# Second layer: bias rows moved into two 32-row groups for the PE bias matmul, and the block-diagonal loads split between the SP and ACT queues

A Trainium2 kernel in raw Bass, reviewed for correctness before it was run.

## The reference

~~~python
import numpy as np
import jax
import jax.numpy as jnp
def _softmax(x, axis=-1):
    return jax.nn.softmax(x, axis=axis)
def _gelu(x):
    return jax.nn.gelu(x, approximate=True)
def _silu(x):
    return jax.nn.silu(x)
def _sigmoid(x):
    return jax.nn.sigmoid(x)
def _layernorm(x, axis=-1, eps=1e-05):
    m = jnp.mean(x, axis=axis, keepdims=True)
    v = jnp.var(x, axis=axis, keepdims=True)
    return (x - m) / jnp.sqrt(v + eps)
def _scatter_add(tgt, idx, src, axis=0):
    return tgt.at[idx].add(src)
def _segment_sum(src, seg, n):
    return jax.ops.segment_sum(src, seg, n)
kernel_name = 'mk_conv_preact_d2_conv_nhwc128_r4_c935c3'
def setup_inputs(seed: int=0):
    np.random.seed(seed)
    _w = jnp.asarray
    def _rec_inputs():
        import jax
        import jax.numpy as jnp
        _gk = jax.random.key(seed)
        x = -0.000125 + 0.9999 * jax.random.normal(jax.random.fold_in(_gk, 1), (16, 32, 32, 32), jnp.float32)
        return x
    x = _rec_inputs()
    def _L0_conv_setup():
        import jax, jax.numpy as jnp
        import numpy as np
        N, L, D = (16, 32, 32)
        H, C = (8, 16)
        EPS = 1e-05
        key = jax.random.key(seed)
        ks = jax.random.split(key, 10)
        s = 0.02
        return {'z': jax.random.normal(ks[0], (N, L, L, D), dtype=jnp.float32), 'ln_w': jnp.ones((D,), jnp.float32), 'ln_b': jnp.zeros((D,), jnp.float32), 'Wq': jax.random.normal(ks[1], (D, H * C), jnp.float32) * s, 'Wk': jax.random.normal(ks[2], (D, H * C), jnp.float32) * s, 'Wv': jax.random.normal(ks[3], (D, H * C), jnp.float32) * s, 'Wg': jax.random.normal(ks[4], (D, H * C), jnp.float32) * s, 'bg': jnp.zeros((H * C,), jnp.float32), 'Wo': jax.random.normal(ks[5], (H * C, D), jnp.float32) * s, 'bo': jnp.zeros((D,), jnp.float32)}
    _L0_conv_all = _L0_conv_setup()
    _L0_conv_in = {k: v for k, v in _L0_conv_all.items() if k in ('ln_w', 'ln_b', 'Wq', 'Wk', 'Wv', 'Wg', 'bg', 'Wo', 'bo')}
    del _L0_conv_all
    def _L1_conv_setup():
        import jax, jax.numpy as jnp
        import numpy as np
        EPS = 1e-05
        AXIS = 1
        def _sparse_norm(x, alpha, beta):
            m = jnp.mean(x)
            v = jnp.var(x)
            nv = jax.lax.stop_gradient((x - m) * jax.lax.rsqrt(v + EPS))
            return alpha * nv + beta
        def _lin(x, W, b):
            return jnp.einsum('bijc,oc->bijo', x, W) + b
        key = jax.random.key(seed)
        ks = jax.random.split(key, 8)
        L, Cin, Cd = (128, 32, 32)
        g = 1.0 / np.sqrt(2.0)
        std_proj = g * np.sqrt(2.0 / (Cin + Cd))
        std_gate = np.sqrt(2.0 / (Cin + Cd))
        def w(k, o, i, s):
            return (jax.random.normal(k, (o, i), jnp.float32) * s).astype(jnp.float32)
        return {'z': jax.random.normal(ks[0], (1, L, L, Cin), jnp.float32), 'alpha_in': jnp.ones((1,), jnp.float32), 'beta_in': jnp.zeros((1,), jnp.float32), 'W_la': w(ks[1], Cd, Cin, std_proj), 'b_la': jnp.zeros((Cd,), jnp.float32), 'W_ga': w(ks[2], Cd, Cin, std_gate), 'b_ga': jnp.zeros((Cd,), jnp.float32), 'W_lb': w(ks[3], Cd, Cin, std_proj), 'b_lb': jnp.zeros((Cd,), jnp.float32), 'W_gb': w(ks[4], Cd, Cin, std_gate), 'b_gb': jnp.zeros((Cd,), jnp.float32), 'alpha_o': jnp.ones((1,), jnp.float32), 'beta_o': jnp.zeros((1,), jnp.float32), 'W_go': w(ks[5], Cin, Cin, std_gate), 'b_go': jnp.zeros((Cin,), jnp.float32), 'W_lo': w(ks[6], Cin, Cd, std_proj), 'b_lo': jnp.zeros((Cin,), jnp.float32)}
    _L1_conv_all = _L1_conv_setup()
    _L1_conv_in = {k: v for k, v in _L1_conv_all.items() if k in ('alpha_in', 'beta_in', 'W_la', 'b_la', 'W_ga', 'b_ga', 'W_lb', 'b_lb', 'W_gb', 'b_gb', 'alpha_o', 'beta_o', 'W_go', 'b_go', 'W_lo', 'b_lo')}
    del _L1_conv_all
    return {'x': x, 'L0_conv_ln_w': _L0_conv_in['ln_w'], 'L0_conv_ln_b': _L0_conv_in['ln_b'], 'L0_conv_Wq': _L0_conv_in['Wq'], 'L0_conv_Wk': _L0_conv_in['Wk'], 'L0_conv_Wv': _L0_conv_in['Wv'], 'L0_conv_Wg': _L0_conv_in['Wg'], 'L0_conv_bg': _L0_conv_in['bg'], 'L0_conv_Wo': _L0_conv_in['Wo'], 'L0_conv_bo': _L0_conv_in['bo'], 'L1_conv_alpha_in': _L1_conv_in['alpha_in'], 'L1_conv_beta_in': _L1_conv_in['beta_in'], 'L1_conv_W_la': _L1_conv_in['W_la'], 'L1_conv_b_la': _L1_conv_in['b_la'], 'L1_conv_W_ga': _L1_conv_in['W_ga'], 'L1_conv_b_ga': _L1_conv_in['b_ga'], 'L1_conv_W_lb': _L1_conv_in['W_lb'], 'L1_conv_b_lb': _L1_conv_in['b_lb'], 'L1_conv_W_gb': _L1_conv_in['W_gb'], 'L1_conv_b_gb': _L1_conv_in['b_gb'], 'L1_conv_alpha_o': _L1_conv_in['alpha_o'], 'L1_conv_beta_o': _L1_conv_in['beta_o'], 'L1_conv_W_go': _L1_conv_in['W_go'], 'L1_conv_b_go': _L1_conv_in['b_go'], 'L1_conv_W_lo': _L1_conv_in['W_lo'], 'L1_conv_b_lo': _L1_conv_in['b_lo']}
def reference(x, L0_conv_ln_w, L0_conv_ln_b, L0_conv_Wq, L0_conv_Wk, L0_conv_Wv, L0_conv_Wg, L0_conv_bg, L0_conv_Wo, L0_conv_bo, L1_conv_alpha_in, L1_conv_beta_in, L1_conv_W_la, L1_conv_b_la, L1_conv_W_ga, L1_conv_b_ga, L1_conv_W_lb, L1_conv_b_lb, L1_conv_W_gb, L1_conv_b_gb, L1_conv_alpha_o, L1_conv_beta_o, L1_conv_W_go, L1_conv_b_go, L1_conv_W_lo, L1_conv_b_lo):
    import jax
    import jax.numpy as jnp
    def _L0_conv_ref(z, ln_w, ln_b, Wq, Wk, Wv, Wg, bg, Wo, bo):
        import jax, jax.numpy as jnp
        import numpy as np
        N, L, D = (16, 32, 32)
        H, C = (8, 16)
        EPS = 1e-05
        n, l, _, d = z.shape
        mu = jnp.mean(z, axis=-1, keepdims=True)
        var = jnp.var(z, axis=-1, keepdims=True)
        zn = (z - mu) * jax.lax.rsqrt(var + EPS) * ln_w + ln_b
        q = (zn @ Wq).reshape(n, l, l, H, C)
        k = (zn @ Wk).reshape(n, l, l, H, C)
        v = (zn @ Wv).reshape(n, l, l, H, C)
        g = jax.nn.sigmoid(zn @ Wg + bg).reshape(n, l, l, H, C)
        att = jnp.einsum('iabhc,jabhc->ijabh', q, k) * (1.0 / np.sqrt(C))
        att = jax.nn.softmax(att, axis=1)
        o = jnp.einsum('ijabh,jabhc->iabhc', att, v) * g
        out = o.reshape(n, l, l, H * C) @ Wo + bo
        return out
    def _L1_conv_ref(z, alpha_in, beta_in, W_la, b_la, W_ga, b_ga, W_lb, b_lb, W_gb, b_gb, alpha_o, beta_o, W_go, b_go, W_lo, b_lo):
        import jax, jax.numpy as jnp
        import numpy as np
        EPS = 1e-05
        AXIS = 1
        def _sparse_norm(x, alpha, beta):
            m = jnp.mean(x)
            v = jnp.var(x)
            nv = jax.lax.stop_gradient((x - m) * jax.lax.rsqrt(v + EPS))
            return alpha * nv + beta
        def _lin(x, W, b):
            return jnp.einsum('bijc,oc->bijo', x, W) + b
        zn = _sparse_norm(z, alpha_in, beta_in)
        a = jax.nn.sigmoid(_lin(zn, W_ga, b_ga)) * _lin(zn, W_la, b_la)
        b = jax.nn.sigmoid(_lin(zn, W_gb, b_gb)) * _lin(zn, W_lb, b_lb)
        if AXIS == 1:
            k = jnp.einsum('bitc,bjtc->bijc', a, b)
        else:
            k = jnp.einsum('btic,btjc->bijc', a, b)
        kn = _sparse_norm(k, alpha_o, beta_o)
        return jax.nn.sigmoid(_lin(zn, W_go, b_go)) * _lin(kn, W_lo, b_lo)
    def _gn(v, G=32, eps=1e-05):
        B_, H_, W_, C_ = v.shape
        g = v.reshape(B_, H_, W_, G, C_ // G)
        m = jnp.mean(g, axis=(1, 2, 4), keepdims=True)
        s = jnp.var(g, axis=(1, 2, 4), keepdims=True)
        return ((g - m) / jnp.sqrt(s + eps)).reshape(v.shape)
    def _ln_c(v, eps=1e-06):
        m = jnp.mean(v, axis=-1, keepdims=True)
        s = jnp.var(v, axis=-1, keepdims=True)
        return (v - m) / jnp.sqrt(s + eps)
    def _ln_t(v, eps=1e-05):
        m = jnp.mean(v, axis=-1, keepdims=True)
        s = jnp.var(v, axis=-1, keepdims=True)
        return (v - m) / jnp.sqrt(s + eps)
    def _to_tokens(v):
        B_, H_, W_, C_ = v.shape
        return v.reshape(B_, H_ * W_, C_)
    def _from_tokens(t, like):
        return t.reshape(like.shape)
    x = x + _L0_conv_ref(_gn(x), L0_conv_ln_w, L0_conv_ln_b, L0_conv_Wq, L0_conv_Wk, L0_conv_Wv, L0_conv_Wg, L0_conv_bg, L0_conv_Wo, L0_conv_bo)
    x = x + _L1_conv_ref(_gn(x), L1_conv_alpha_in, L1_conv_beta_in, L1_conv_W_la, L1_conv_b_la, L1_conv_W_ga, L1_conv_b_ga, L1_conv_W_lb, L1_conv_b_lb, L1_conv_W_gb, L1_conv_b_gb, L1_conv_alpha_o, L1_conv_beta_o, L1_conv_W_go, L1_conv_b_go, L1_conv_W_lo, L1_conv_b_lo)
    return x
_drawn_inputs = setup_inputs
def setup_inputs(seed=0):
    import zlib
    import numpy as np
    out = dict(_drawn_inputs(seed))
    spreads = {'L0_conv_ln_w': (1.0, 0.6),
     'L0_conv_ln_b': (0.0, 0.8),
     'L0_conv_bg': (0.0, 0.8),
     'L0_conv_bo': (0.0, 0.1),
     'L1_conv_b_la': (0.0, 0.324),
     'L1_conv_b_ga': (0.0, 0.649),
     'L1_conv_b_lb': (0.0, 0.293),
     'L1_conv_b_gb': (0.0, 0.487),
     'L1_conv_b_go': (0.0, 0.471),
     'L1_conv_b_lo': (0.0, 0.3)}
    factors = {'L0_conv_Wq': 8.0,
     'L0_conv_Wk': 8.0,
     'L0_conv_Wv': 8.0,
     'L0_conv_Wg': 8.0,
     'L0_conv_Wo': 8.0}
    for name, (base, spread) in spreads.items():
        noise = np.random.default_rng([zlib.crc32(name.encode()), seed]).standard_normal(out[name].shape)
        drawn = base * np.exp(spread * noise) if base else spread * noise
        out[name] = jnp.asarray(drawn.astype(out[name].dtype))
    for name, factor in factors.items():
        out[name] = (out[name] * factor).astype(out[name].dtype)
    return out
~~~

## The kernel before

This version passed the check below.

Parts that the change does not touch are left out, as marked.

~~~python
import concourse.bass as bass
from concourse import mybir
from contextlib import ExitStack
f32 = mybir.dt.float32
f16 = mybir.dt.float16
bf16 = mybir.dt.bfloat16
ACT = mybir.ActivationFunctionType
ALU = mybir.AluOpType
AX = mybir.AxisListType
N, L, D, H, C = 16, 32, 32, 8, 16
A2, A4 = 4, 8
SB = 4
NS = L // SB
QS = SB * A4
COLS = QS * N
HP = H // 2
EPS = 1e-5
HI, LO = 0, 1
def build(nc, x, ln_w, ln_b, Wq, Wk, Wv, Wg, bg, Wo, bo, al_in, be_in, W_la, b_la, W_ga, b_ga,
          W_lb, b_lb, W_gb, b_gb, al_o, be_o, W_go, b_go, W_lo, b_lo, out):
    ctx = ExitStack()
    with ctx:
        def sb(name, shape, dt=f32):
            return ctx.enter_context(nc.sbuf_tensor(name, shape, dt))
        sem_names = {}
        def sem(name):
            s = ctx.enter_context(nc.semaphore(name))
# ... lines 28 to 37 left out
        Z = sb("Z", [128, 2, A4, 2, A2, D, SB], f16)
        t_sb = sb("t_sb", [128, 2, QS, H, N], f16)
        S_sb = sb("S_sb", [128, QS, A2, N])
        PP = sb("PP", [128, 2, QS, 128], f16)
        P2 = PP[:, 0].rearrange("p q (k m) -> p q k m", k=2)
        PT = PP[:, 1]
# ... lines 44 to 76 left out
        gn_sh = sb("gn_sh", [128, D])
        scrap = sb("scrap", [128, 1])
        minus_half = sb("minus_half", [128, D])
        ln_inv = sb("ln_inv", [128, A2 * SB])
        ln_mu = sb("ln_mu", [128, 2, A2 * SB])
        ln_var = sb("ln_var", [128, 2, A2 * SB])
        ln_ve = sb("ln_ve", [128, 2, A2 * SB])
        ln_rs = sb("ln_rs", [128, 2, A2 * SB])
        st1 = sb("st1", [128, 2, NS, N])
        w1_in = sb("w1_in", [128, A2, D])
        w2_in = sb("w2_in", [64, A2, D])
        w12_f = sb("w12_f", [128, 192])
        W1_p = sb("W1_p", [128, 2, 2, 2, D, 2], f16)
        Wgo_bd = sb("Wgo_bd", [128, 2, A2, D], f16)
        Wlo_bd = sb("Wlo_bd", [128, A2, D])
        b1_in = sb("b1_in", [128, 2, 2, D])
        b1_r = sb("b1_r", [128, 2, 2, 2, D])
        b1_s = sb("b1_s", [128, 3, 2, 2, D], bf16)
        B1 = sb("B1", [128, 2, 2, D, A2], bf16)
        ones_bf = sb("ones_bf", [128, 128], bf16)
        ones_col = sb("ones_col", [128, 1])
        col = sb("col", [128, 17])
        g2 = sb("g2", [128, 12, N])
        ksum = sb("ksum", [128, 2, 8])
        ksum2 = sb("ksum2", [128, 2])
        (Bgo, Blo, Ain, Bin, Aout, Bout, V, RV, KR, KS, KT, CV, T0, BGH, RW, BOH, BLH) = range(17)
        gn_sq = th[:, :, :, :].rearrange("p k h c -> p (k h c)").rearrange("p (e m) -> p e m", e=A2)
        gn_x = [S_sb[:, 16 * k:16 * k + 16].rearrange("p q a n -> p (q a n)") for k in (0, 1)]
        z1 = [t_sb[:, k].rearrange("p q h i -> p (q h i)").rearrange("p (a n b) -> p a n b", a=A4, n=N)
              for k in (HI, LO)]
        z1f = [v.rearrange("p (f n b) -> p f n b", f=A4, n=4)
               for v in (zc[:, :, :, :, :].rearrange("p k a b d -> p (k a b d)"), sq[:, :])]
        a_buf = [u_sb[:, 2 * k:2 * k + 2].rearrange("p h q i -> p (h q i)")
                 .rearrange("p (c i) -> p c i", c=D) for k in (0, 1)]
        b_buf = [u_sb[:, 4 + 2 * k:6 + 2 * k].rearrange("p h q i -> p (h q i)")
                 .rearrange("p (c i) -> p c i", c=D) for k in (0, 1)]
        x_perm = u_sb[:, :, :, :].rearrange("p h q i -> p (h q i)").rearrange("p (b e d) -> p b e d", b=L, e=A2)
        bbd = [PP[:, :, :, :].rearrange("p k q m -> p (k q m)").bitcast(f32)
               .rearrange("p (n c j) -> p n c j", n=4, j=L), x_tok[:, :, :, :].rearrange("p a b c -> p (a b c)").rearrange("p (n c j) -> p n c j", n=4, j=L)]
        gt = [S_sb[:, 4 * k:4 * k + 4].rearrange("p q a n -> p (q a n)")
              .rearrange("p (m c a) -> p m (c a)", a=A2, m=2) for k in range(6)]
        bank_p = lambda i: PS[(0, 1, 2, 5, 6, 7)[i % 6]]
        x1_nfb = xT[:, :].rearrange("p (b n f) -> p b n f", f=A4, n=N)
        k_sb = og[:, :, :].rearrange("p h c -> p (h c)")
# ... lines 121 to 133 left out
        zn_dram = nc.dram_tensor("zn_dram", [N, A4, NS, 2, A2, D * SB], f16, kind="Internal").ap()
        k_dram = nc.dram_tensor("k_dram", [D, A4, A2, N * L], f32, kind="Internal").ap()
        PS = [ctx.enter_context(nc.psum_tensor(f"PS{i}", [128, 512], f32)) for i in range(8)]
# ... lines 137 to 141 left out
        bank_w = PS[7]
        x_in = [sem(f"x_in{i}") for i in range(A2)]
        wts_in = sem("wts_in")
        wts2_in = sem("wts2_in")
        zeros_w = sem("zeros_w")
        zeros_z = sem("zeros_z")
        sq_ok = sem("sq_ok")
        sqred = sem("sqred")
        gn_ok = sem("gn_ok")
        x_sum = sem("x_sum")
        rsq = sem("rsq")
        rsq_k = sem("rsq_k")
        gn_mm = sem("gn_mm")
        wT_mm = sem("wT_mm")
        wprep = sem("wprep")
        wprep_a = sem("wprep_a")
        zeros_w2 = sem("zeros_w2")
        wprep2 = sem("wprep2")
        xp_ok = sem("xp_ok")
        xT_mm = sem("xT_mm")
        xT_ok = sem("xT_ok")
        ln_v0 = sem("ln_v0")
        ln_0 = sem("ln_0")
        ln_f = sem("ln_f")
        ln_z = sem("ln_z")
        ln_v = sem("ln_v")
        ln_q = sem("ln_q")
        ln_a = sem("ln_a")
        zn_st = [sem("zn_st0"), sem("zn_st1")]
        Z_ld = [sem("Z_ld0"), sem("Z_ld1")]
        zbd_ld = sem("zbd_ld")
        zT_mm = sem("zT_mm")
        zT_ok = sem("zT_ok")
        t_mm = sem("t_mm")
        t_hi = sem("t_hi")
        t_lo = sem("t_lo")
        g_mm = sem("g_mm")
# ... lines 179 to 199 left out
        g2_mm = sem("g2_mm")
        bbd_z = sem("bbd_z")
        z1_m = [sem("z1_m0"), sem("z1_m1")]
        z1_h = sem("z1_h")
# ... lines 204 to 206 left out
        pj_th = sem("pj_th")
        pj_ok = sem("pj_ok")
        bbd_ld = [sem("bbd_ld0"), sem("bbd_ld1")]
        k_mm = sem("k_mm")
        k_cp = sem("k_cp")
        k_sq = sem("k_sq")
# ... lines 213 to 230 left out
        LOOPS = (NS - 4) // 2
        LO_ORDER = (0, 1, 2, 3, 6, 7, 4, 5)
        FIN_ORDER = (0, 2, 1, 4, 3, 5, 7, 6)
        PE_X1 = (0, 1, 3, 6)
        ADD_ORDER = tuple(i for i in FIN_ORDER if i not in PE_X1)
        FIN_BANK = (5, 3, 0, 4, 1, 7, 6, 2)
        ACT_OUT = (0, 1, 2, 3, 5)
        NZ_MASKS, NZ_Z = 15, 3
        WTS, WTS2 = 16 * 9, 16 * 16
        def bcast(ap, axis, n):
            v = ap.unsqueeze(axis)
            return v.to_broadcast([n if i == axis else s for i, s in enumerate(v.shape)])
        edb = lambda z: z.rearrange("p e b d -> p e d b")
        def wait_zn(engine, j):
            if j == 0:
                engine.wait_ge(ln_0, LZ0)
            else:
                engine.wait_ge(ln_z, LZ * j)
        block = ctx.enter_context(nc.Block())
        x_src = x.rearrange("n (f e) b c -> (n f) e (b c)", e=A2)
        out_dst = out.rearrange("n (f e) b c -> (n f) e (b c)", e=A2)
        def sp_store(sp, j, par):
            wait_zn(sp, j)
            sp.dma_start(zn_dram.rearrange("n f s k e m -> (n f) s (k e m)")[:, bass.ds(j, 1)],
                         zn_tok[:, par].rearrange("p k e d b -> p (k e d b)").unsqueeze(1)).then_inc(zn_st[par], 16)
        def sp_period(sp, j, par, half, last=False):
            sp.wait_ge(zT_ok, j + 1)
            if j == 1:
                sp.wait_ge(s_mm, 4)
            for e in range(A2):
                rows = slice(D * e, D * e + D)
                sp.dma_start(zbd[rows, e], znT[rows]).then_inc(zbd_ld, 16)
            if not last:
                sp_store(sp, j + 1, 1 - par)
            else:
                sp.wait_ge(u_mm, 8 * (j - 1))
            sp.wait_ge(zn_st[par], 16 * (half + 1))
            for copy in range(2):
                for e in range(A2):
                    r0 = 64 * copy + N * e
                    sp.dma_start(Z[r0:r0 + N, par, :, :, e].rearrange("p f k d b -> p f k (d b)"),
                                 zn_dram[:, :, bass.ds(j, 1), :, e].rearrange("n f s k m -> n (f s) k m")
                                 ).then_inc(Z_ld[par], 16)
        def k_store(engine, g):
            engine.wait_ge(k_cp, 2 * g + 2)
            src = k_sb.rearrange("p (s c m) -> p s c m", s=2, c=8)[:, g % 2]
            dst = k_dram[:, :, :, 128 * g:128 * g + 128]
            engine.dma_start(dst.rearrange("(c8 c4) f e m -> c4 (f e) c8 m", c4=4)
                             .rearrange("c4 i c8 m -> (c4 i) c8 m"), src).then_inc(k_st[g % 2], 16)
        def k_load(engine, g):
            engine.wait_ge(k_st[g % 2], 16 * (g // 2 + 1))
            for e in range(A2):
                engine.dma_start(kT.rearrange("p (f m) -> p f m", f=A4)[D * e:D * e + D, :, 128 * g:128 * g + 128],
                                 k_dram[:, :, e, 128 * g:128 * g + 128]).then_inc(kT_ld[g], 16)
        @block.sync
        def _(sp):
            for e in range(A2):
                sp.dma_start(x_tok[:, e].rearrange("p b d -> p (b d)"), x_src[:, e]).then_inc(x_in[e], 16)
            for k, w in enumerate((Wq, Wk)):
                sp.dma_start(wq_in[:, k], w).then_inc(wts_in, 16)
            sp.dma_start(wg_in[:, :, :].rearrange("p h c -> p (h c)"),
                         Wg.unsqueeze(0).to_broadcast([A2, D, H * C])).then_inc(wts_in, 16)
# ... lines 293 to 300 left out
                sp.dma_start(w1_in[D * m:D * m + D], w.unsqueeze(1).to_broadcast([D, A2, D])).then_inc(wts2_in, 16)
            for m, w in enumerate((W_go, W_lo)):
                sp.dma_start(w2_in[D * m:D * m + D], w.unsqueeze(1).to_broadcast([D, A2, D])).then_inc(wts2_in, 16)
            sp.wait_ge(zeros_w, 1)
            for m, b in enumerate((b_ga, b_gb, b_la, b_lb)):
                sp.dma_start(b1_in[0:65:32, m // 2, m % 2], b.partition_broadcast(3)).then_inc(wts2_in, 16)
            for k, b in ((Bgo, b_go), (Blo, b_lo)):
                sp.dma_start(col[:, k:k + 1], b.unsqueeze(0).to_broadcast([A2, D]).unsqueeze(2)).then_inc(wts2_in, 16)
            for k, v in ((Ain, al_in), (Bin, be_in), (Aout, al_o), (Bout, be_o)):
                sp.dma_start(col[:, k:k + 1], v.partition_broadcast(128)).then_inc(wts2_in, 16)
            sp.wait_ge(zeros_z, NZ_MASKS + NZ_Z)
            sp_store(sp, 0, 0)
            for j in range(3):
                sp_period(sp, j, j % 2, j // 2)
            for it in range(LOOPS):
                for i in range(2):
                    sp_period(sp, 2 * it + 3 + i, 1 - i, it + 1 + i)
            sp_period(sp, NS - 1, 1, NS // 2 - 1, last=True)
            def bbd_load(g):
                sp.wait_ge(pj_ok, 16 * (g + 1))
                if g == 0:
                    sp.wait_ge(bbd_z, 2)
                if g >= 2:
                    sp.wait_ge(k_mm, 2 * (g - 1))
                for n in range(4):
                    rows = slice(L * n, L * n + L)
                    sp.dma_start(bbd[g % 2][rows, n].rearrange("p c j -> p (c j)"),
                                 b_buf[g % 2][rows].rearrange("p c j -> p (c j)")).then_inc(bbd_ld[g % 2], 16)
            bbd_load(0)
            bbd_load(1)
            k_store(sp, 0)
            k_load(sp, 0)
            bbd_load(2)
            k_store(sp, 1)
            k_load(sp, 1)
            k_store(sp, 2)
            k_load(sp, 2)
            for i in range(0, NS, 2):
                sp.wait_ge(x2_cp[0], len([m for m in ACT_OUT if m < i + 2]))
                if i >= 4:
                    sp.wait_ge(x2_cp[1], i + 2 - len([m for m in ACT_OUT if m < i + 2]))
                sp.dma_start(out_dst[:, :, SB * D * i:SB * D * (i + 2)],
                             out_tok[:, :, SB * i:SB * (i + 2)].rearrange("p e b d -> p e (b d)")).then_inc(out_st, 16)
            sp.wait_ge(out_st, 16 * (NS // 2))
        def pool_ln_front(pool, j, par):
            z = zc[:, par].rearrange("p e b d -> p e (b d)").rearrange("p e (b d) -> p e b d", d=D)
            if j >= 2:
                wait_zn(pool, j - 2)
            nc.gpsimd.tensor_tensor(z, x_tok[:, :, bass.ds(j * SB, SB), :],
                                    bcast(bcast(gn_r[:, :], 1, SB), 1, A2), ALU.mult).then_inc(ln_f, 1)
            pool.wait_ge(ln_f, LF * (j - 1) + 1)
            zf = zc[:, par].rearrange("p e b d -> p (e b) d")
            nc.gpsimd.tensor_tensor(zf, zf, bcast(gn_sh[:, :], 1, A2 * SB), ALU.add).then_inc(ln_f, 1)
        def pool_ln_rstd(pool, j, par):
            pool.wait_ge(ln_v, LV * (j + 1))
            nc.gpsimd.tensor_tensor(ln_rs[:, par], ln_ve[:, par], minus_half[:, 0:A2 * SB], ALU.pow).then_inc(ln_z, 1)
        def pool_ln_scale(pool, j, par):
            zf = zc[:, par].rearrange("p e b d -> p (e b) d")
            pool.wait_ge(ln_z, LZ * (j - 1) + 1)
            nc.gpsimd.tensor_tensor(zf, zf, bcast(ln_rs[:, par], 2, D), ALU.mult).then_inc(ln_z, 1)
            pool.wait_ge(ln_z, LZ * (j - 1) + 2)
            nc.gpsimd.tensor_tensor(zf, zf, bcast(w_bc[:, :], 1, A2 * SB), ALU.mult).then_inc(ln_z, 1)
            pool.wait_ge(ln_z, LZ * (j - 1) + 3)
            nc.gpsimd.tensor_tensor(zf, zf, bcast(b_bc[:, :], 1, A2 * SB), ALU.add).then_inc(ln_z, 1)
        def pool_ln_low(pool, j, par):
            pool.wait_ge(ln_a, j + 1)
            nc.gpsimd.tensor_tensor(zn_tok[:, par, LO], edb(zc[:, par]), zn_tok[:, par, HI], ALU.subtract).then_inc(ln_z, 1)
        def pool_norm(pool, m, ks):
            pool.wait_ge(p_rec, 2 * m + ks[0] // 2 + 1)
            for k in ks:
                P = S_sb[:, 8 * k:8 * k + 8].rearrange("p q a n -> p (q a) n")
                nc.gpsimd.tensor_tensor(P, P, bcast(rden[:, 32 * k:32 * k + 32], 2, N), ALU.mult).then_inc(p_nrm, 1)
        def p_low(engine, ops, m, ks):
            for k in ks:
                P = S_sb[:, 8 * k:8 * k + 8].rearrange("p q a n -> p q (a n)")
                engine.wait_ge(p_hi, 4 * m + k + 1)
                ops.tensor_tensor(P2[:, 8 * k:8 * k + 8, LO], P, P2[:, 8 * k:8 * k + 8, HI],
                                  ALU.subtract).then_inc(p_lo, 1)
# ... lines 379 to 382 left out
        def pool_period(pool, j, par, tail=True, stats=True):
            LN = j + 1 < NS
            own = tail and not (j == 1)
            if LN:
                pool_ln_rstd(pool, j + 1, 1 - par)
# ... lines 388 to 400 left out
            if j + 3 < NS:
                pool_ln_front(pool, j + 3, 1 - par)
        def z1_norm(engine, ops, g, done):
            for n in range(4 * g, 4 * g + 4):
                ops.tensor_scalar(z1f[g % 2][:, :, n % 4], xT[:, :].rearrange("p (b n f) -> p f b n", f=A4, n=N)[:, :, :, n],
                                  g2[:, 10, n:n + 1], g2[:, 11, n:n + 1], ALU.mult, ALU.add).then_inc(done, 1)
        def z1_low(engine, ops, g, done):
            halves = 2 if g == 0 else 1
            for k in range(halves):
                fs = slice(A4 // halves * k, A4 // halves * (k + 1))
                engine.wait_ge(z1_h, g + k + 1 + (g > 0))
                ops.tensor_tensor(z1[LO][:, fs, 4 * g:4 * g + 4], z1f[g % 2][:, fs], z1[HI][:, fs, 4 * g:4 * g + 4],
                                  ALU.subtract).then_inc(done, 1)
        def pool_clear2():
# ... lines 415 to 418 left out
            zeros(Wlo_bd[:, :, :].rearrange("p e d -> p (e d)"))
            nc.gpsimd.memset(ones_bf[:, :], 1.0)
            nc.gpsimd.memset(ones_col[:, :], 1.0)
            nc.gpsimd.memset(allsum[:, 0], 1.0 / (A2 * N * D))
            nc.gpsimd.memset(allsum[:, 1], 1.0 / (N * L * L * D)).then_inc(zeros_w2, 1)
        @block.gpsimd
        def _(pool):
# ... lines 426 to 456 left out
            for k in range(2):
                nc.gpsimd.memset(Z[:, k].rearrange("p f k e d b -> p (f k e d b)").bitcast(f32), 0.0).then_inc(zeros_z, 1)
            pool.wait_ge(gn_ok, 9)
            pool.wait_ge(wts_in, WTS)
            pool_ln_front(pool, 1, 1)
            pool_clear2()
            pool_ln_front(pool, 2, 0)
            for j in range(3):
                pool_period(pool, j, j % 2, tail=j >= 1, stats=False)
            for it in range(LOOPS):
                for i in range(2):
                    pool_period(pool, 2 * it + 3 + i, 1 - i)
            for j in range(NS - 1, NS + 2):
                pool_period(pool, j, j % 2, tail=j <= NS)
            nc.gpsimd.memset(bbd[1].rearrange("p n c j -> p (n c j)"), 0.0).then_inc(bbd_z, 1)
            pool.wait_ge(bbd_z, 1)
            for r in range(3):
                pool.wait_ge(wprep2, WPREP2 - 3 + r)
                row = slice(32 * r, 32 * r + 1)
                nc.gpsimd.tensor_copy(B1[row, :, :, :, :].rearrange("p k m d e -> p (k m d) e"),
                                      bcast(b1_s[row, r].rearrange("p k m d -> p (k m d)"), 2, A2)).then_inc(wprep2, 1)
            pool.wait_ge(wprep2, WPREP2)
            pool.wait_ge(u_mm, 8 * NS)
            nc.gpsimd.memset(bbd[0].rearrange("p n c j -> p (n c j)"), 0.0).then_inc(bbd_z, 1)
            pool.wait_ge(g2_ok, 15)
            z1_norm(pool, nc.gpsimd, 1, z1_m[1])
            pool.wait_ge(z1_l[0], 2)
            z1_norm(pool, nc.gpsimd, 2, z1_m[1])
            pool.wait_ge(z1_l[0], 3)
            z1_norm(pool, nc.gpsimd, 3, z1_m[1])
            z1_low(pool, nc.gpsimd, 2, z1_l[1])
            z1_low(pool, nc.gpsimd, 3, z1_l[1])
            pool.wait_ge(k_ok, 3)
            nc.gpsimd.tensor_tensor(col[:, KR:KR + 1], col[:, RV:RV + 1], minus_half[:, 0:1], ALU.pow).then_inc(rsq_k, 1)
            for i in ADD_ORDER:
                pool.wait_ge(lo_g, FIN_ORDER.index(i) + 1)
                nc.gpsimd.tensor_tensor(fin(x2, i), fin(x2, i), fin(xT, i), ALU.add).then_inc(x2_ok, 1)
        def act_ln_square(act, j, par):
            act.wait_ge(ln_v, LV * j + 2)
# ... lines 496 to 512 left out
        def act_weights(act):
# ... lines 514 to 518 left out
            nc.scalar.copy(w12_f[:, 128:192], PS[6][:, 128:192]).then_inc(wprep_a, 1)
        def act_period(act, j, par, half, tail=True, B=True, A=True, LN=True):
            s, m = j - 2, j - 1
            early = j < 2
# ... lines 523 to 610 left out
        def _(act):
# ... lines 612 to 632 left out
            for g in range(A2):
                rows = slice(D * g, D * g + D)
                nc.scalar.mul(A_bd[rows, HI, :, g], PS[1][rows, 0:256].rearrange("p (h d) -> p h d", h=H),
                              0.25).then_inc(wprep_a, 1)
# ... lines 637 to 659 left out
            def z1_high(g):
                if g == 0:
                    act.wait_ge(z1_m[0], 4)
                else:
                    act.wait_ge(z1_m[1], 4 * g)
                halves = 2 if g == 0 else 1
                for k in range(halves):
                    fs = slice(A4 // halves * k, A4 // halves * (k + 1))
                    nc.scalar.copy(z1[HI][:, fs, 4 * g:4 * g + 4], z1f[g % 2][:, fs]).then_inc(z1_h, 1)
            z1_high(0)
            def gates(g):
                for f in range(A4):
                    if A4 * g + f in (2, 6, 13):
                        z1_high((2, 6, 13).index(A4 * g + f) + 1)
                    i = A4 * g + f
                    act.wait_ge(pj_mm, i + 1)
                    if i >= 6:
                        act.wait_ge(pj_ok, 2 * (i - 5))
                    nc.scalar.activation(gt[i % 6].rearrange("p m x -> p (m x)"), bank_p(i)[:, 0:256],
                                         ACT.Tanh, scale=0.5).then_inc(pj_th, 1)
            def k_copy(i):
                g, h = divmod(i, 2)
                if i == 0:
                    act.wait_ge(z1_l[1], 2)
                act.wait_ge(k_mm, i + 1)
                if g >= 2:
                    act.wait_ge(k_st[g % 2], 16)
                if g < 3:
                    dst = k_sb.rearrange("p (s c m) -> p s c m", s=2, c=8)[:, g % 2, 4 * h:4 * h + 4]
                    dst, src = dst.rearrange("p c m -> p (c m)"), PS[3 + h][:, :]
                else:
                    act.wait_ge(k_sq, i - 1)
                    dst = k_last.rearrange("p (i c) -> p i c", c=D)[:, :, 16 * h:16 * h + 16]
                    src = PS[5 + h][:, :].rearrange("p (i c) -> p i c", c=16)
                nc.scalar.activation(dst, src, ACT.Identity, accum_out=ksum[:, 0, i:i + 1]).then_inc(k_cp, 1)
                nc.scalar.activation(sq[:, 512 * h:512 * h + 512], PS[(5 if g == 3 else 3) + h][:, :], ACT.Square,
                                     accum_out=ksum[:, 1, i:i + 1]).then_inc(k_sq, 1)
            def k_copies(g):
                for h in range(2):
# ... lines 699 to 780 left out
        def dve_period(dve, j, par, tail=True, B=True, A=True, stats=True):
# ... lines 782 to 826 left out
            for k in range(4 if A else 0):
                S = bank_s(k)[:, :].rearrange("p (r n) -> p r n", n=N)
# ... lines 829 to 833 left out
                nc.vector.tensor_tensor(S_sb[:, 8 * k:8 * k + 8].rearrange("p q a n -> p (q a) n"), S,
                                        bcast(nmax[:, k % 2], 2, N), ALU.subtract).then_inc(s_sub, 1)
                if k == 1 and stats:
                    dve_stats_sq(dve, s - 1)
# ... lines 838 to 844 left out
        def dve_weights2(dve):
            dve.wait_ge(zeros_w2, 1)
            dve.wait_ge(wprep_a, 9)
            for g in range(A2):
                rows = slice(D * g, D * g + D)
                for kind in range(2):
                    nc.vector.tensor_copy(W1_p[rows, HI, kind, :, :, g % 2].rearrange("p m d -> p (m d)"),
                                          w12_f[rows, 64 * kind:64 * kind + 64]).then_inc(wprep2, 1)
                nc.vector.tensor_copy(Wgo_bd[rows, HI, g], w12_f[rows, 128:160]).then_inc(wprep2, 1)
                nc.vector.tensor_copy(Wlo_bd[rows, g], w12_f[rows, 160:192]).then_inc(wprep2, 1)
            dve.wait_ge(wprep2, 16)
            for g in range(A2):
                rows = slice(D * g, D * g + D)
                for kind in range(2):
                    nc.vector.tensor_tensor(W1_p[rows, LO, kind, :, :, g % 2].rearrange("p m d -> p (m d)"),
                                            w12_f[rows, 64 * kind:64 * kind + 64],
                                            W1_p[rows, HI, kind, :, :, g % 2].rearrange("p m d -> p (m d)"),
                                            ALU.subtract).then_inc(wprep2, 1)
                nc.vector.tensor_tensor(Wgo_bd[rows, LO, g], w12_f[rows, 128:160], Wgo_bd[rows, HI, g],
                                        ALU.subtract).then_inc(wprep2, 1)
        def dve_biases2(dve):
            dve.wait_ge(wts2_in, WTS2)
            nc.vector.tensor_scalar(b1_in[:, 1], b1_in[:, 1], 0.5, None, ALU.mult).then_inc(wprep2, 1)
            n = 16 + 12 + 1
            rest = b1_in[:, :, :, :]
            for r in range(3):
                dve.wait_ge(wprep2, n)
                nc.vector.tensor_copy(b1_s[:, r], rest).then_inc(wprep2, 1)
                n += 1
                dve.wait_ge(wprep2, n)
                if r < 2:
                    nc.vector.tensor_tensor(b1_r[:, r], rest, b1_s[:, r], ALU.subtract).then_inc(wprep2, 1)
                    n += 1
                    rest = b1_r[:, r]
# ... lines 879 to 882 left out
        def _(dve):
# ... lines 884 to 900 left out
            dve.wait_ge(wT_mm, 1)
            nc.vector.tensor_copy(wqT[:, :, :], bcast(PS[4][:, 0:D], 1, A2)).then_inc(wprep, 1)
            nc.vector.tensor_copy(wkT[:, :], PS[4][:, D:2 * D]).then_inc(wprep, 1)
            dve.wait_ge(gn_mm, 1)
# ... lines 905 to 919 left out
            dve.wait_ge(gn_ok, 9)
            nc.vector.tensor_tensor(zf, zf, bcast(gn_sh[:, :], 1, A2 * SB), ALU.add).then_inc(ln_0, 1)
            dve_ln_centre(dve, 0, 0)
            dve.wait_ge(wprep, 1)
            dve.wait_ge(zeros_z, NZ_MASKS)
            nc.vector.tensor_tensor(wqTm, bcast(wqT[:, :, :].rearrange("p e d -> p (e d)"), 1, H),
                                    bcast(headmask[:, :], 2, 128), ALU.mult).then_inc(wprep, 1)
            dve_ln_rstd(dve, 0, 0)
            dve.wait_ge(ln_v, LV)
            nc.vector.reciprocal(ln_inv[:, :], ln_ve[:, 0]).then_inc(ln_v0, 1)
            dve.wait_ge(ln_0, 3)
            for n, by in ((4, bcast(ln_rs[:, 0], 2, D)), (5, bcast(w_bc[:, :], 1, A2 * SB))):
                nc.vector.tensor_tensor(zf, zf, by, ALU.mult).then_inc(ln_0, 1)
                dve.wait_ge(ln_0, n)
            nc.vector.tensor_tensor(zf, zf, bcast(b_bc[:, :], 1, A2 * SB), ALU.add).then_inc(ln_0, 1)
            dve.wait_ge(ln_a, 1)
            nc.vector.tensor_tensor(zn_tok[:, 0, LO], edb(zc[:, 0]), zn_tok[:, 0, HI], ALU.subtract).then_inc(ln_0, 1)
# ... lines 937 to 990 left out
            for i in range(4 * A4):
                g, f = divmod(i, A4)
                if f == 0 and g >= 2:
                    dve.wait_ge(k_mm, 2 * (g - 1))
                    dve.wait_ge(bbd_ld[g % 2], 64 * (g // 2))
                dve.wait_ge(pj_th, i + 1)
                lin = bank_p(i)[:, 256:512].rearrange("p (m c a) -> p m c a", a=A2, m=2)
                for m, dst in ((0, a_buf), (1, b_buf)):
                    nc.vector.scalar_tensor_tensor(out=dst[g % 2][:, :, A2 * f:A2 * f + A2],
                                                   in0=gt[i % 6][:, m].rearrange("p (c a) -> p c a", a=A2),
                                                   scalar=1.0, in1=lin[:, m], op0=ALU.add,
                                                   op1=ALU.mult).then_inc(pj_ok, 1)
                if i == 2:
                    z1_low(dve, nc.vector, 1, z1_l[0])
            def kstep(n, ins):
                ins.then_inc(k_ok, 1)
                dve.wait_ge(k_ok, n)
            def lo_evict(ns):
                for n in ns:
                    dve.wait_ge(lo_mm, n + 1)
# ... lines 1011 to 1037 left out
            for i in (4, 6, 7):
                dve.wait_ge(x2_mm, i + 1)
                nc.vector.tensor_copy(out_tok[:, :, SB * i:SB * i + SB].rearrange("p e b d -> p b e d"),
                                      PS[FIN_BANK[i]][:, :].rearrange("p (b e d) -> p b e d", b=SB, e=A2)
                                      ).then_inc(x2_cp[1], 1)
        def mm(o, l, r, start=True, stop=True):
            return nc.tensor.matmul(o, l, r, start=start, stop=stop)
        def split_mm(o, wt, mv):
# ... lines 1046 to 1136 left out
        def pe_out(pe, s):
# ... lines 1138 to 1141 left out
            last.then_inc(w_mm, 1)
        def pe_period(pe, j, par, half, B=True, A=True):
            s, m = j - 2, j - 1
            if not B:
# ... lines 1146 to 1183 left out
        def _(pe):
# ... lines 1185 to 1189 left out
            pe.wait_ge(gn_ok, 4)
            mm(PS[0][:, 0:2 * D], seqsum[:, :], gn_sum[:, :, :].rearrange("p k d -> p (k d)")).then_inc(gn_mm, 1)
            pe.wait_ge(xp_ok, A2)
            for i in range(NS):
# ... lines 1194 to 1201 left out
                if i == 4:
                    pe.wait_ge(wprep, 3)
                    for h in range(H):
                        last = mm(PS[1][:, D * h:D * h + D], wqTm[:, h], wkT[:, :])
                    last.then_inc(wT_mm, 1)
            pe.wait_ge(wts2_in, WTS2)
            nc.tensor.transpose(PS[6][:, 0:128], w1_in[:, :, :].rearrange("p g d -> p (g d)"),
                                ident[:, :]).then_inc(wT_mm, 1)
            nc.tensor.transpose(PS[6][:, 128:192], w2_in[:, :, :].rearrange("p g d -> p (g d)"),
                                ident[0:64, 0:64]).then_inc(wT_mm, 1)
            pe.wait_ge(xT_ok, NS)
            pe.wait_ge(wprep, 7)
            for j in range(3):
                pe_period(pe, j, j % 2, 0, B=j == 2)
            for it in range(LOOPS):
                for i in range(2):
                    pe_period(pe, 2 * it + 3 + i, 1 - i, it + i)
            for j in range(NS - 1, NS + 2):
                pe_period(pe, j, j % 2, j // 2 - 1, A=j < NS)
            pe.wait_ge(wprep2, WPREP2)
            pe.wait_ge(g2_ok, 1)
            mm(PS[0][:, 0:2 * N], chsum[:, :], g2[:, 0:2].rearrange("p k n -> p (k n)")).then_inc(g2_mm, 1)
            pe.wait_ge(g2_ok, 8)
            mm(PS[1][:, 0:1], allsum[:, 0], col[:, V:V + 1]).then_inc(g2_mm, 1)
            mm(PS[7][:, 0:1], Wlo_bd[:, :, :].rearrange("p e d -> p (e d)"), ones_col[:, :]).then_inc(g2_mm, 1)
            pe.wait_ge(g2_ok, 10)
            def bias1(i):
                if i >= 6:
                    pe.wait_ge(pj_ok, 2 * (i - 5))
                elif i == 5:
                    pe.wait_ge(g2_ok, 16)
                mm(bank_p(i)[:, :], ones_bf[:, :], B1[:, :, :, :, :].rearrange("p k m d e -> p (k m d e)"), True, False)
            def tile1(i, r, w, z, stop):
                g, f = divmod(i, A4)
                rows = slice(64 * r, 64 * r + 64)
                return mm(bank_p(i)[:, :].rearrange("p (x e) -> p x e", e=A2)[:, :, 2 * r:2 * r + 2],
                          z1[z][rows, f, 4 * g:4 * g + 4].rearrange("p n b -> p (n b)"),
                          W1_p[rows, w].rearrange("p k m d e -> p (k m d) e"), False, stop)
            def project(g):
                for i in range(A4 * g, A4 * g + A4, 2):
                    f = i % A4
                    for phase in range(2):
                        for w, z in ((HI, HI), (LO, HI), (HI, LO)):
                            if phase == 0 and w == HI and f in (0, 4):
                                if z == HI:
                                    pe.wait_ge(z1_h, 1 + f // 4 if g == 0 else g + 2)
                                else:
                                    pe.wait_ge(z1_l[g // 2], (1 + f // 4, 3, 1, 2)[g])
                            for k in range(2):
                                last = tile1(i + k, k ^ phase, w, z, phase == 1 and z == LO)
                                if z == LO:
                                    last.then_inc((pj_ph, pj_mm)[phase], 1)
                        if phase == 0 and i + 2 < 4 * A4:
                            bias1(i + 2)
                            bias1(i + 3)
                        if phase == 0:
                            pe.wait_ge(pj_ph, i + 2)
            def triangle(g):
                pe.wait_ge(bbd_ld[g % 2], 64 * (g // 2 + 1))
                for h in range(2):
                    i = 2 * g + h
                    if i >= 2:
                        pe.wait_ge(k_sq, i - 1)
                    for c in range(16 * h, 16 * h + 16):
                        c8, c4 = divmod(c, 4)
                        last = mm(PS[3 + i % 2][L * c4:L * c4 + L, 128 * (c8 % 4):128 * (c8 % 4) + 128],
                                  a_buf[g % 2][:, c], bbd[g % 2][:, :, c])
                    last.then_inc(k_mm, 1)
            bias1(0)
            bias1(1)
# ... lines 1272 to 1278 left out
            def out_gates(js):
                for j in js:
                    if j < 2:
                        pe.wait_ge(pj_ok, 62 + 2 * j)
                    else:
                        pe.wait_ge(go_th, j - 1)
                    split_mm(PS[j % 2][:, :], [Wgo_bd[:, p].rearrange("p e d -> p (e d)") for p in (HI, LO)],
                             [z1_u(p, j) for p in (HI, LO)]
                             ).then_inc(go_mm, 1)
            def lo(ns):
                for n in ns:
                    u = LO_ORDER[n]
                    if n == 0:
                        pe.wait_ge(pj_ok, 60)
                    if n >= 2:
                        pe.wait_ge(lo_ev, n - 1)
                    if u < 6:
                        pe.wait_ge(kT_ld[u // 2], 64)
                    else:
                        pe.wait_ge(k3_ok, 2)
                    mm(bank_lo(n)[:, :], Wlo_bd[:, :, :].rearrange("p e d -> p (e d)"), kT_u(u)).then_inc(lo_mm, 1)
            def triangle_last(h):
                pe.wait_ge(pj_ok, 64)
                for c in range(16 * h, 16 * h + 16):
                    for n in range(4):
                        rows = slice(L * n, L * n + L)
                        last = mm(PS[5 + h][rows, :].rearrange("p (i c) -> p i c", c=16)[:, :, c % 16],
                                  b_buf[1][rows, c], a_buf[1][rows, c])
                last.then_inc(k_mm, 1)
            def transpose_last():
                pe.wait_ge(k_cp, 8)
# ... lines 1310 to 1328 left out
            pe.wait_ge(k_sq, 8)
            mm(PS[6][:, 0:16], allsum[:, 1], ksum[:, :, :].rearrange("p k i -> p (k i)")).then_inc(ks_mm, 1)
            out_gates((4, 5))
            fin_bank_x1(0)
# ... lines 1333 to 1354 left out
_INS = ["x", "L0_conv_ln_w", "L0_conv_ln_b", "L0_conv_Wq", "L0_conv_Wk", "L0_conv_Wv", "L0_conv_Wg", "L0_conv_bg",
# ... lines 1356 to 1358 left out
def kernel(**inputs):
# ... lines 1360 to 1364 left out
    for name in _INS:
        a = _np.ascontiguousarray(inputs[name])
        arrays[f"in_{name}"] = a
        args.append(nc.dram_tensor(f"in_{name}", a.shape, mybir.dt.from_np(a.dtype), kind="ExternalInput").ap())
    out = nc.dram_tensor("out_x", (N, L, L, D), f32, kind="ExternalOutput").ap()
# ... lines 1370 to 1373 left out
~~~

## The change

The bias matmul that opens each projection bank now contracts over 32 rows instead of 128. It alternates between row groups 0 and 64, so that neighbouring tiles can overlap on the PE array. Pool expands the three bf16 bias parts into a one-partition staging tile, `b1_x`, from which both row groups of `B1` are to be filled, with `b1_ld` telling the PE when they are ready. The four block loads of each `bbd` group are shared, two on SP and two on ACT, to shorten the wait before each triangle product.

~~~diff
--- before.py
+++ after.py
@@ -91,8 +91,9 @@
         Wlo_bd = sb("Wlo_bd", [128, A2, D])
         b1_in = sb("b1_in", [128, 2, 2, D])
         b1_r = sb("b1_r", [128, 2, 2, 2, D])
         b1_s = sb("b1_s", [128, 3, 2, 2, D], bf16)
+        b1_x = sb("b1_x", [1, 3, 2, 2, D, A2], bf16)
         B1 = sb("B1", [128, 2, 2, D, A2], bf16)
         ones_bf = sb("ones_bf", [128, 128], bf16)
         ones_col = sb("ones_col", [128, 1])
         col = sb("col", [128, 17])
@@ -156,8 +157,9 @@
         wprep = sem("wprep")
         wprep_a = sem("wprep_a")
         zeros_w2 = sem("zeros_w2")
         wprep2 = sem("wprep2")
+        b1_ld = sem("b1_ld")
         xp_ok = sem("xp_ok")
         xT_mm = sem("xT_mm")
         xT_ok = sem("xT_ok")
         ln_v0 = sem("ln_v0")
@@ -270,8 +272,18 @@
                     r0 = 64 * copy + N * e
                     sp.dma_start(Z[r0:r0 + N, par, :, :, e].rearrange("p f k d b -> p f k (d b)"),
                                  zn_dram[:, :, bass.ds(j, 1), :, e].rearrange("n f s k m -> n (f s) k m")
                                  ).then_inc(Z_ld[par], 16)
+        def bbd_load(engine, g, ns):
+            engine.wait_ge(pj_ok, 16 * (g + 1))
+            if g == 0:
+                engine.wait_ge(bbd_z, 2)
+            if g >= 2:
+                engine.wait_ge(k_mm, 2 * (g - 1))
+            for n in ns:
+                rows = slice(L * n, L * n + L)
+                engine.dma_start(bbd[g % 2][rows, n].rearrange("p c j -> p (c j)"),
+                                 b_buf[g % 2][rows].rearrange("p c j -> p (c j)")).then_inc(bbd_ld[g % 2], 16)
         def k_store(engine, g):
             engine.wait_ge(k_cp, 2 * g + 2)
             src = k_sb.rearrange("p (s c m) -> p s c m", s=2, c=8)[:, g % 2]
             dst = k_dram[:, :, :, 128 * g:128 * g + 128]
@@ -315,23 +327,13 @@
             for it in range(LOOPS):
                 for i in range(2):
                     sp_period(sp, 2 * it + 3 + i, 1 - i, it + 1 + i)
             sp_period(sp, NS - 1, 1, NS // 2 - 1, last=True)
-            def bbd_load(g):
-                sp.wait_ge(pj_ok, 16 * (g + 1))
-                if g == 0:
-                    sp.wait_ge(bbd_z, 2)
-                if g >= 2:
-                    sp.wait_ge(k_mm, 2 * (g - 1))
-                for n in range(4):
-                    rows = slice(L * n, L * n + L)
-                    sp.dma_start(bbd[g % 2][rows, n].rearrange("p c j -> p (c j)"),
-                                 b_buf[g % 2][rows].rearrange("p c j -> p (c j)")).then_inc(bbd_ld[g % 2], 16)
-            bbd_load(0)
-            bbd_load(1)
+            bbd_load(sp, 0, (0, 1))
+            bbd_load(sp, 1, (0, 1))
             k_store(sp, 0)
             k_load(sp, 0)
-            bbd_load(2)
+            bbd_load(sp, 2, (0, 1))
             k_store(sp, 1)
             k_load(sp, 1)
             k_store(sp, 2)
             k_load(sp, 2)
@@ -471,11 +473,10 @@
             nc.gpsimd.memset(bbd[1].rearrange("p n c j -> p (n c j)"), 0.0).then_inc(bbd_z, 1)
             pool.wait_ge(bbd_z, 1)
             for r in range(3):
                 pool.wait_ge(wprep2, WPREP2 - 3 + r)
-                row = slice(32 * r, 32 * r + 1)
-                nc.gpsimd.tensor_copy(B1[row, :, :, :, :].rearrange("p k m d e -> p (k m d) e"),
-                                      bcast(b1_s[row, r].rearrange("p k m d -> p (k m d)"), 2, A2)).then_inc(wprep2, 1)
+                nc.gpsimd.tensor_copy(b1_x[:, r].rearrange("p k m d e -> p (k m d) e"),
+                                      bcast(b1_s[0:1, r].rearrange("p k m d -> p (k m d)"), 2, A2)).then_inc(wprep2, 1)
             pool.wait_ge(wprep2, WPREP2)
             pool.wait_ge(u_mm, 8 * NS)
             nc.gpsimd.memset(bbd[0].rearrange("p n c j -> p (n c j)"), 0.0).then_inc(bbd_z, 1)
             pool.wait_ge(g2_ok, 15)
@@ -676,8 +677,10 @@
                     if i >= 6:
                         act.wait_ge(pj_ok, 2 * (i - 5))
                     nc.scalar.activation(gt[i % 6].rearrange("p m x -> p (m x)"), bank_p(i)[:, 0:256],
                                          ACT.Tanh, scale=0.5).then_inc(pj_th, 1)
+                    if f == 1 and g >= 1:
+                        bbd_load(act, g - 1, (2, 3))
             def k_copy(i):
                 g, h = divmod(i, 2)
                 if i == 0:
                     act.wait_ge(z1_l[1], 2)
@@ -1218,8 +1221,9 @@
                     pe_period(pe, 2 * it + 3 + i, 1 - i, it + i)
             for j in range(NS - 1, NS + 2):
                 pe_period(pe, j, j % 2, j // 2 - 1, A=j < NS)
             pe.wait_ge(wprep2, WPREP2)
+            pe.wait_ge(b1_ld, 16 * 6)
             pe.wait_ge(g2_ok, 1)
             mm(PS[0][:, 0:2 * N], chsum[:, :], g2[:, 0:2].rearrange("p k n -> p (k n)")).then_inc(g2_mm, 1)
             pe.wait_ge(g2_ok, 8)
             mm(PS[1][:, 0:1], allsum[:, 0], col[:, V:V + 1]).then_inc(g2_mm, 1)
@@ -1229,9 +1233,10 @@
                 if i >= 6:
                     pe.wait_ge(pj_ok, 2 * (i - 5))
                 elif i == 5:
                     pe.wait_ge(g2_ok, 16)
-                mm(bank_p(i)[:, :], ones_bf[:, :], B1[:, :, :, :, :].rearrange("p k m d e -> p (k m d e)"), True, False)
+                rows = slice(64 * (i % 2), 64 * (i % 2) + D)
+                mm(bank_p(i)[:, :], ones_bf[rows, :], B1[rows].rearrange("p k m d e -> p (k m d e)"), True, False)
             def tile1(i, r, w, z, stop):
                 g, f = divmod(i, A4)
                 rows = slice(64 * r, 64 * r + 64)
                 return mm(bank_p(i)[:, :].rearrange("p (x e) -> p x e", e=A2)[:, :, 2 * r:2 * r + 2],
~~~

## The check

The check is the build for the chip, then a run in the instruction-level simulator with its race detector on. The run must end, and the outputs must be finite and agree with the reference within bounds. The ways it can end:

A. it passes
B. a data race: two accesses to the same memory (SBUF, PSUM or DRAM) that nothing orders, a PSUM bank conflict among them
C. a semaphore race: a wait that different increments can meet, or an increment or clear that is not ordered with a wait and can change what the wait sees
D. deadlock or hang: instructions wait on each other for ever, whether the build finds the cycle, the simulator stops, or the run times out
E. NaN or inf turns up in an output or on the way
F. wrong values: finite, but they differ from the reference by more than the check allows
G. a read of memory that was never written or still holds another tile's data, or an access out of bounds
H. the build refuses the kernel: no space, an operand or instruction that the hardware rules do not allow, or a check of the builder such as low-precision accumulation
I. the chip stops the program with an error

## The review, before the run

**`B1`, `b1_x` and `b1_ld` (least trusted).** Before the change, Pool wrote the three bias parts straight into `B1` at rows 0, 32 and 64. It then raised `wprep2`, and the PE's `pe.wait_ge(wprep2, WPREP2)` ordered the reads.

Now Pool writes only `b1_x[:, r]`. `B1` therefore needs a second move: three parts into each of the row groups starting at 0 and 64, which makes six transfers. The new wait `pe.wait_ge(b1_ld, 16 * 6)` has exactly that count. The Trainium skill's DMA page says a DMA brings its semaphore to 16 once all its data has landed, so 96 means six completed DMAs.

The search for those six DMAs finds none.
- `b1_ld` appears in two places, its declaration and the PE wait.
- The SP hunk only changes the `bbd_load` calls.
- The Pool hunk only retargets the copies, and their increments still go to `wprep2`.
- The ACT hunk only adds `bbd_load(act, g - 1, (2, 3))`, which increments `bbd_ld`.
- No added line reads `b1_x` or writes `B1`.
- The left-out lines are unchanged from a version that had no `b1_ld`, so they cannot increment it. The hunk offsets (+1, +2, +12, +2, +1, +3, +4) agree with each other, so no hunk is missing.

The semaphore stays at 0 against a wait for 96. The PE finishes every `pe_period`, passes `WPREP2`, and stops there.

`g2_mm` is therefore never raised after this point, and no `pj_mm` comes. Pool stops no later than `g2_ok >= 15`. SP's first `bbd_load` waits on `pj_ok >= 16`. ACT can get no further than `pj_mm` in `gates`. No engine can free the PE.

Without the wait, the bias rows of `B1` would not be filled and the values would be wrong. With the wait, that matmul is never reached.

**What runs before the stop.**
- Pool's copies read `b1_s[0:1, r]`. Row 0 is one of the loaded rows `0:65:32`, so it holds the bias.
- DVE makes 16 + 12 + 1 + 5 = 34 increments of `wprep2`, and Pool adds three. That fits `WPREP2 - 3 + r` starting at 34, so the copies are ordered after the writer.
- The three copies write disjoint slices of `b1_x`, so they do not conflict.
- Shapes agree: `b1_x[:, r]` becomes [1, 128, 4], and the broadcast source is the same.
- `b1_x` takes 3·2·2·32·4·2 = 3072 bytes per partition. The full SBUF total is not visible, so a small risk of running out of space remains.

**Split `bbd` loads.**
- Each group gets two increments of 16 from SP and two from ACT, hence 64. This matches the PE's `64 * (g // 2 + 1)` and DVE's `64 * (g // 2)`.
- For g = 2, both issuers wait for `k_mm >= 2`. That follows the PE's full wait of 64 on `bbd_ld[0]`, so increments of the two generations cannot mix.
- ACT calls it at i = 8g + 1 for group g − 1 and needs `pj_ok >= 16g`. The `pj_th` values that DVE needs for this are already raised, so the call does not wait on itself.
- ACT waits for `bbd_z >= 2` at its group 0, and its later loads follow in program order. The row sets (0, 1) and (2, 3) are disjoint.
- DVE reuses `b_buf[g % 2]` only after all four loads have landed.

**`bias1` operands.** `ones_bf[rows, :]` and `B1[rows]` both have 32 rows starting at partition 0 or 64. The output is 512 fp32 columns, one full bank. This is legal, and the contraction would be right if the rows held data.

**Numerics.** Nothing changed is reached with finite but wrong data before the stop.

Chances: A 1%, B 1%, C 1%, D 92%, E 0.5%, F 1%, G 1%, H 2%, I 0.5%.

Forecast: D

## The result

The version deadlocked.

~~~text
DeadlockException: Deadlock detected!
simulate(): machine quiescent with 40 timeline(s) still parked — deadlock:
  core 0 I-1181: parked on SemWait { wait: SyncWait { sync_type: semaphore, id: 163, ant_name: Some("g2_ok"), wait_mode: sem_ge_imm, wait_value: Some(12), wait_reg: None }, receive_overhead_ns: 8 }
  core 0 I-1182: parked on DeviceAcquire { device: Engine { engine: Activation, component: WAIT_STAGE }, role: OTHER, parts: DeviceParts { mask: 65535, mode: 0 } }
  core 0 I-1184: parked on DeviceAcquire { device: Engine { engine: Activation, component: WAIT_STAGE }, role: OTHER, parts: DeviceParts { mask: 65535, mode: 0 } }
  core 0 I-1185: parked on DeviceAcquire { device: Engine { engine: Activation, component: WAIT_STAGE }, role: OTHER, parts: DeviceParts { mask: 65535, mode: 0 } }
  core 0 I-1187: parked on DeviceAcquire { device: Engine { engine: Activation, component: WAIT_STAGE }, role: OTHER, parts: DeviceParts { mask: 65535, mode: 0 } }
  core 0 I-1189: parked on DeviceAcquire { device: Engine { engine: Activation, component: WAIT_STAGE }, role: OTHER, parts: DeviceParts { mask: 65535, mode: 0 } }
  core 0 I-1191: parked on DeviceAcquire { device: Engine { engine: Activation, component: WAIT_STAGE }, role: OTHER, parts: DeviceParts { mask: 65535, mode: 0 } }
  core 0 I-1193: parked on DeviceAcquire { device: Engine { engine: Activation, component: WAIT_STAGE }, role: OTHER, parts: DeviceParts { mask: 65535, mode: 0 } }
  core 0 I-1195: parked on DeviceAcquire { device: Engine { engine: Activation, component: WAIT_STAGE }, role: OTHER, parts: DeviceParts { mask: 65535, mode: 0 } }
  core 0 I-1201: parked on DeviceAcquire { device: Engine { engine: Activation, component: ISSUE_QUEUE }, role: OTHER, parts: DeviceParts { mask: 65535, mode: 0 } }
  core 0 I-2079: parked on SemWait { wait: SyncWait { sync_type: semaphore, id: 164, ant_name: Some("g2_mm"), wait_mode: sem_ge_imm, wait_value: Some(1), wait_reg: None }, receive_overhead_ns: 7 }
  core 0 I-2081: parked on DeviceAcquire { device: Engine { engine: DVE, component: WAIT_STAGE }, role: OTHER, parts: DeviceParts { mask: 65535, mode: 0 } }
  core 0 I-2083: parked on DeviceAcquire { device: Engine { engine: DVE, component: WAIT_STAGE }, role: OTHER, parts: DeviceParts { mask: 65535, mode: 0 } }
  core 0 I-2084: parked on DeviceAcquire { device: Engine { engine: DVE, component: WAIT_STAGE }, role: OTHER, parts: DeviceParts { mask: 65535, mode: 0 } }
  core 0 I-2086: parked on DeviceAcquire { device: Engine { engine: DVE, component: WAIT_STAGE }, role: OTHER, parts: DeviceParts { mask: 65535, mode: 0 } }
[cut]
~~~

## The repair

A later version passed the same check. Against the failing version:

~~~diff
--- before.py
+++ after.py
@@ -322,18 +322,23 @@
                 sp.dma_start(col[:, k:k + 1], v.partition_broadcast(128)).then_inc(wts2_in, 16)
             sp.wait_ge(zeros_z, NZ_MASKS + NZ_Z)
             sp_store(sp, 0, 0)
             for j in range(3):
                 sp_period(sp, j, j % 2, j // 2)
             for it in range(LOOPS):
                 for i in range(2):
                     sp_period(sp, 2 * it + 3 + i, 1 - i, it + 1 + i)
             sp_period(sp, NS - 1, 1, NS // 2 - 1, last=True)
+            sp.wait_ge(wprep2, WPREP2)
+            for t in range(2):
+                for r in range(3):
+                    sp.dma_start(B1[64 * t + r:64 * t + r + 1].rearrange("p k m d e -> p (k m d e)"),
+                                 b1_x[:, r].rearrange("p k m d e -> p (k m d e)")).then_inc(b1_ld, 16)
             bbd_load(sp, 0, (0, 1))
             bbd_load(sp, 1, (0, 1))
             k_store(sp, 0)
             k_load(sp, 0)
             bbd_load(sp, 2, (0, 1))
             k_store(sp, 1)
             k_load(sp, 1)
             k_store(sp, 2)
             k_load(sp, 2)
~~~

## Why

**The fault.** The change moves the bias into `B1` in two steps but contains only the first. Pool used to copy each part straight into `B1[row, ...]`. It now writes a staging tile: `nc.gpsimd.tensor_copy(b1_x[:, r]...)`, with its increment still on `wprep2`. The second step, from `b1_x` into the row groups of `B1` at 0 and 64, is absent.

The consumer was changed as though that step existed: `pe.wait_ge(b1_ld, 16 * 6)`. The name `b1_ld` occurs only in its declaration and in this wait. The left-out lines are untouched by the change and come from a version without that semaphore, so they cannot raise it. Its value stays 0 against a required 96.

**Code order.** On the PE the sequence after the last `pe_period` is:
1. `pe.wait_ge(wprep2, WPREP2)`
2. `pe.wait_ge(b1_ld, 16 * 6)`
3. `pe.wait_ge(g2_ok, 1)`
4. the matmul into `PS[0][:, 0:2 * N]` with `.then_inc(g2_mm, 1)`

Step 1 can be met: DVE makes 16 + 12 + 1 + 5 = 34 increments and Pool three more. Step 2 cannot, so step 4 never issues.

This is not a ring of engines waiting on each other. It starts with one wait that has no producer, and the other engines queue up behind it:
- DVE is parked on `g2_mm` with `wait_value: Some(1)`. That increment is step 4, after the PE's stop.
- ACT is parked on `g2_ok` with `wait_value: Some(12)`. The code that raises `g2_ok` is left out. DVE being parked nearby makes it the likely source.
- ACT's entry puts `g2_ok` below 12, so Pool can go no further than `pool.wait_ge(g2_ok, 15)`.
- By the code, SP stops in its first `bbd_load`, on `pj_ok` at 16. `pj_ok` follows `pj_th`, which follows `pj_mm`, which the PE would raise only later.

The remaining parked entries shown are waiting to acquire an ACT or DVE `WAIT_STAGE` or the ACT `ISSUE_QUEUE`. They are instructions stacked behind those two waits.

**The repair.** SP gains six transfers, `for t in range(2)` by `for r in range(3)`, each from `b1_x[:, r]` into `B1[64 * t + r:64 * t + r + 1]` with `.then_inc(b1_ld, 16)`. Six times 16 is 96, exactly the PE's wait.

The line `sp.wait_ge(wprep2, WPREP2)` orders these reads after Pool's three writes of `b1_x`. The block sits before `bbd_load(sp, 0, (0, 1))`, which matters. Placed after it, SP would wait for `pj_ok`, which needs the PE, which would be waiting for `b1_ld`.

This is a cure. It supplies both the increments and the data: rows 0 to 2 and 64 to 66 lie inside the slices `64 * (i % 2)` to `64 * (i % 2) + D` that `bias1` reads. Deleting the PE's wait would remove this stop but leave the bias out of `B1`; that was not run.

No line of the repair is unrelated. The split of `bbd_load` between SP and ACT, the 32-row bias matmul and the size of `b1_x` stand unchanged in the passing version, so none of them caused the failure.

**What is not settled.** The message is cut before any PE, Pool or SP entry, so the PE's parked wait is read from the code. The value `g2_ok` had reached, and the lines that raise it, are not shown.

## On a chip

A chip should hang as well, since the PE would wait for a semaphore that no instruction in the program increments. The Trainium skill, under "Debugging Trainium Hangs", lists an unsatisfiable semaphore wait as one of the causes of a kernel-level hang; no chip run is shown.

## The review in hindsight

The review was right, and for the right reason. The deciding step was to take the new semaphore and look for its producers: "`b1_ld` appears in two places, its declaration and the PE wait."

It then closed the gap left by unseen code: lines unchanged from a version without `b1_ld` cannot increment it. It also checked that the hunk offsets add up, which rules out a missing hunk between those shown that changes the line count, though not one that replaces lines one for one.

It placed the stop correctly, before the first `g2_mm`, which is the value DVE is reported waiting for. Its limit for ACT, "no further than `pj_mm` in `gates`", was an upper bound; the run shows ACT held earlier, on `g2_ok`.

Its finding that the `bbd` split was safe is borne out by the passing version, which keeps it.

## What to carry to other kernels

When a change adds a semaphore, list every increment of it and add them up against every wait before reading anything else; a wait with no producer parks everything behind it. When a direct write is replaced by a staging buffer, check that some line reads the staging buffer and some line still writes the final one. The engines a deadlock report prints may only be victims: follow each parked wait back to the engine that should raise it, and look at the first unmet wait there.
